# A change to a kernel

A Trainium2 kernel in raw Bass. Each change is traced through the code before it is run; then its result is given, and at the end why.

## The inputs

The reference program's inputs, by name, type and shape:

~~~text
L0_attn_query: float32 [1, 4096, 256]
L0_attn_Wq: float32 [256, 256]
L0_attn_bq: float32 [256]
L0_attn_Wk: float32 [256, 256]
L0_attn_bk: float32 [256]
L0_attn_Wv: float32 [256, 256]
L0_attn_bv: float32 [256]
L0_attn_Wo: float32 [256, 256]
L0_attn_bo: float32 [256]
L0_attn_gq: float32 [256]
L0_attn_betaq: float32 [256]
L0_attn_gk: float32 [256]
L0_attn_betak: float32 [256]
L0_attn_gv: float32 [256]
L0_attn_betav: float32 [256]
L0_attn_go: float32 [256]
L0_attn_betao: float32 [256]
L0_attn_scale: float32 []
L0_ffn_scale: float32 [256]
L0_ffn_centroids: float32 [8, 256]
L0_ffn_up_w: float32 [8, 256, 1024]
L0_ffn_down_w: float32 [8, 512, 256]
~~~

## The kernel

This version passes the check below. Parts that the changes do not touch are left out, as marked.

~~~python
from contextlib import ExitStack
import concourse.bass as bass
from concourse import mybir
ALU = mybir.AluOpType
ACT = mybir.ActivationFunctionType
AX = mybir.AxisListType
F32 = mybir.dt.float32
F32R = mybir.dt.float32r
BF16 = mybir.dt.bfloat16
I32 = mybir.dt.int32
U16 = mybir.dt.uint16
P = 128
N = 4096
D = 256
DC = D // P
NT = N // P
E = 8
HID = 512
HC = HID // P
ST = NT + E - 1
PAD = 16
CH = 4
CT = CH * P
NCH = NT // CH
YW = 3 * D + E
ROWA = 2 * D + 1
LN_EPS = 1e-5
RMS_EPS = 1e-6
G_, B_, BETA_, FS_, SCALE_ = 0, 8, 16, 24, 26
NV = 27
C_NEAR, C_TRI, C_PICK, C_SCAN, C_HEAD, C_SUM, C_END = 0, 384, 640, 896, 1024, 1152, 1280
def build(nc, x, wq, wk, wv, wo, vectors, centroids, up_w, down_w, consts, blocks, eye, out):
    with ExitStack() as ctx:
        sem = lambda name: ctx.enter_context(nc.semaphore(name))
        block_arena = [(nc.sbuf_base + 63) // 64 * 64]
        def place(name, shape, dt, at=None):
            size = 4 if dt in (F32, F32R, I32) else 2
            for n in shape[1:]:
                size *= n
            size = (size + 31) // 32 * 32
            if at is None:
                at = block_arena[0]
                block_arena[0] += size
            return nc.alloc_sbuf_tensor_at(name, shape, dt, offset=at), at
        up_sb, at_up = place("up_sb", [P, E, DC, 2 * HID], F32)
        down_sb, at_down = place("down_sb", [P, E, HC, D], F32)
        xs, _ = place("xs", [P, NT, D], F32, at=at_up)
        q_sp, _ = place("q_sp", [P, NT, D], BF16, at=at_up + 4 * NT * D)
        k_sp, _ = place("k_sp", [P, NT, D], BF16, at=at_up + 6 * NT * D)
        w_raw, _ = place("w_raw", [P, 4, DC, D], F32, at=at_down)
        diag, _ = place("diag", [P, 8, P], F32, at=at_down + 8192)
        w_cen, _ = place("w_cen", [P, DC, YW + D], F32, at=at_down + 12288)
        diag16, _ = place("diag16", [P, 3, 8, P], BF16, at=at_down + 20736)
        sgn_row, _ = place("sgn_row", [P, 4, D], F32, at=at_down + 26880)
        v_sp, at_v = place("v_sp", [P, PAD + NT + PAD, D], BF16)
        q_t, at_q = place("q_t", [P, DC, N], BF16)
        blk_tab, _ = place("blk_tab", [P, N], BF16)
        w_hi, at_w = place("w_hi", [P, DC, YW], F32R)
        w_lo, at_w2 = place("w_lo", [P, DC, YW], F32R)
        a_sp = [place(f"a_sp{k}", [P, DC, CT], F32R, at=at_w + 4096 * k)[0] for k in range(2)]
        s_out = [place(f"s_out{k}", [P, CH, D], BF16, at=at_w + 8192 + 2048 * k)[0] for k in range(2)]
        assert at_w2 + 4 * DC * YW - at_w >= 12288
        wo_hi, _ = place("wo_hi", [P, DC, D], F32R)
        wo_lo, _ = place("wo_lo", [P, DC, D], F32R)
        thr, _ = place("thr", [P, 4 * D], F32)
        fs_row, _ = place("fs_row", [P, D], F32)
        b_row, _ = place("b_row", [P, 4 * D], BF16)
        b_pick, _ = place("b_pick", [P, P], BF16)
        xn, at_xn = zip(*[place(f"xn{k}", [P, D + 2], F32) for k in range(4)])
        x_hi, at_xh = zip(*[place(f"x_hi{k}", [P, DC, P], F32R) for k in range(2)])
        x_lo, at_xl = zip(*[place(f"x_lo{k}", [P, DC, P], F32R) for k in range(2)])
        junk = [place(f"junk{k}", [P, D], BF16)[0] for k in range(4)]
        junk_v, _ = place("junk_v", [P, D], BF16)
        sq, at_sq = zip(*[place(f"sq{k}", [P, D], F32) for k in range(2)])
        cst, _ = place("cst", [P, C_END], BF16)
        ident, _ = place("ident", [P, P], F32)
        ident16, _ = place("ident16", [P, P], BF16)
        ones16, _ = place("ones16", [P, P], BF16)
        mean_w, _ = place("mean_w", [P, P], F32)
        ones32, _ = place("ones32", [P, P], F32)
        zeros16, _ = place("zeros16", [P, CT], BF16, at=at_q)
        vec_raw, _ = place("vec_raw", [NV, P], F32, at=at_q + 1024)
        vc, _ = place("vc", [P, NV], F32)
        cen_raw, _ = place("cen_raw", [E, D], F32, at=at_q + 2048)
        small, _ = place("small", [P, 128], F32)
        b16, _ = place("b16", [P, 24], BF16)
        eps4, _ = place("eps4", [P, 4, 4], F32)
        half_neg, _ = place("half_neg", [P, 4], F32)
        st6, _ = place("st6", [P, 2, 6], F32)
        mv2, _ = place("mv2", [P, 2, 2], F32)
        mv, _ = place("mv", [P, NT, 2], F32)
        pw, _ = place("pw", [P, 6, 4], F32)
        pv, _ = place("pv", [P, 4], F32)
        rstd, _ = place("rstd", [P, NT], F32)
        nmr, _ = place("nmr", [P, NT], F32)
        rms, _ = place("rms", [P, NT], F32)
        ss, _ = place("ss", [P, NT, 4], F32)
        rs, _ = place("rs", [P, NT, 4], F32)
        nx, _ = place("nx", [P, NT], F32)
        ny, _ = place("ny", [P, E], F32)
        dots, _ = place("dots", [P, NT, E], F32)
        ra, _ = place("ra", [P, NT, E], F32, at=at_xh[0])
        rb, _ = place("rb", [P, NT, E], F32, at=at_xh[1])
        hot, _ = place("hot", [P, NT, E], F32, at=at_xl[0])
        hot16, _ = place("hot16", [P, NT, E], BF16)
        eidx, _ = place("eidx", [P, E], F32)
        lev, _ = place("lev", [P, NT], F32)
        rt, _ = place("rt", [P, 4, NT], F32)
        r8, _ = place("r8", [P, 6, E], F32)
        pos, _ = place("pos", [P, NT], I32)
        ids, _ = place("ids", [P, NT], I32)
        tile_no, _ = place("tile_no", [P, ST], F32)
        tcmp, _ = place("tcmp", [1, ST, E], F32)
        tex, _ = place("tex", [1, ST], F32)
        expert, _ = place("expert", [1, ST], I32)
        none, _ = place("none", [ST, P], I32)
        slot_id, _ = place("slot_id", [P, ST], I32)
        from_id = [place(f"from_id{k}", [P, 1], I32)[0] for k in range(4)]
        to_id = [place(f"to_id{k}", [P, 1], I32)[0] for k in range(4)]
        from_n, to_n = sem("from_n"), sem("to_n")
        pool_passed, dve_passed = sem("pool_passed"), sem("dve_passed")
        sc16, _ = place("sc16", [P, D], BF16)
        sv_row, _ = place("sv_row", [P, D], F32, at=at_sq[0])
        m_f, _ = place("m_f", [P, D], F32, at=at_xl[1])
        m_hi, _ = place("m_hi", [P, D], BF16, at=at_sq[1])
        m_lo, _ = place("m_lo", [P, D], BF16, at=at_sq[1] + 2 * D)
        neg16, _ = place("neg16", [P, 2], BF16)
        thr2, _ = place("thr2", [P, 2], F32)
# ... lines 129 to 138 left out
        bank = [ctx.enter_context(nc.psum_tensor(f"bank{k}", [P, 512], F32)) for k in range(8)]
        rows_a = nc.dram_tensor("rows_a", (N, ROWA), F32, kind="Internal").ap()
        rows_s = nc.dram_tensor("rows_s", (N, D), BF16, kind="Internal").ap()
        slots = nc.dram_tensor("slots", (ST * P, 1), I32, kind="Internal").ap()
# ... lines 143 to 154 left out
        dve_n, pool_n = sem("dve_n"), sem("pool_n")
        group_n, aggr_done, norm_n, sq_done, out_n, fs_made, neg_made, rows_clear = sem("group_n"), sem("aggr_done"), sem("norm_n"), sem("sq_done"), sem("out_n"), sem("fs_made"), sem("neg_made"), sem("rows_clear")
        stats_done, rstd_done, xn_done, rms_put = sem("stats_done"), sem("rstd_done"), sem("xn_done"), sem("rms_put")
        xt_done, hi_done, lo_done = sem("xt_done"), sem("hi_done"), sem("lo_done")
        row_put = [sem(f"row_put{k}") for k in range(4)]
        qk_done, v_done, squared, qk_rs, v_rs = (sem("qk_done"), sem("v_done"), sem("squared"),
                                                     sem("qk_rs"), sem("v_rs"))
        spiked, dots_done, nx_done, st_n = sem("spiked"), sem("dots_done"), sem("nx_done"), sem("st_n")
        sums_done, qt_done, qt_kept = sem("sums_done"), sem("qt_done"), sem("qt_kept")
        hot_done, ranks_done, pos_done, none_put, id_put, ids_back = (
# ... lines 165 to 173 left out
        eht_done, eht_kept, down_done, z_done, g_done, sg_done, o_done = (
            sem("eht_done"), sem("eht_kept"), sem("down_done"), sem("z_done"), sem("g_done"), sem("sg_done"), sem("o_done"))
        def after(eng, s, count):
            if not isinstance(count, int) or count > 0:
                eng.wait_ge(s, count)
        def tile_of(buffer, t):
            return buffer[:, bass.ds(t, 1), :].rearrange("p a n -> p (a n)")
        def chain(eng, s):
            count = [0]
            def step(ins):
                count[0] += 1
                ins.then_inc(s, 1)
                eng.wait_ge(s, count[0])
            return step
        block = ctx.enter_context(nc.Block())
        @block.sync
        def _(sp):
# ... lines 191 to 197 left out
            sp.dma_start(blk_tab[:, :].bitcast(U16), blocks).then_inc(ld_b, 16)
            sp.dma_start(rows_a[:, D + 1:2 * D + 1], x).then_inc(x_copied, 16)
            sp.wait_ge(none_made, 1)
            sp.dma_start(slots.rearrange("(s p) a -> s (p a)", p=P), none[:, :]).then_inc(none_put, 16)
            sp.wait_ge(setup_done, 1)
            for e in range(0, E, 2):
                sp.dma_start(down_sb[:, e:e + 2, :, :],
                             down_w[e:e + 2].rearrange("e (c p) n -> p e c n", p=P)).then_inc(down_loaded, 16)
            sp.wait_ge(xn_done, NT)
            sp.wait_ge(stats_done, NT)
            sp.wait_ge(sums_done, NT)
# ... lines 209 to 215 left out
        def _(pe):
# ... lines 217 to 251 left out
            def transpose_x(k, i):
                t, s = k + 4 * i, k % 2
                pe.wait_ge(xn_done, t + 1)
                for c in range(DC):
                    last = pe.transpose(bank[s][:, c * P:(c + 1) * P], xn[k % 4][:, c * P:(c + 1) * P], ident[:, :])
                last.then_inc(xt_done, 1)
            def project(k, i):
                t, s = k + 4 * i, k % 2
                pe.wait_ge(lo_done, t + 1)
                after(pe, spiked, 3 * (t - 1))
                after(pe, dots_done, t - 1)
                for b, c0, c1, done in ((2 + s, 0, 2 * D, qk_done), (4 + s, 2 * D, YW, v_done)):
                    first = True
# ... lines 265 to 272 left out
            def accumulate(k, i):
                t = k + 4 * i
                pe.wait_ge(spiked, 3 * (t + 1))
                after(pe, qt_kept, t)
                for c in range(DC):
                    last = pe.transpose(bank[7][:, 64 * c:64 * c + 64].bitcast(BF16),
                                        tile_of(q_sp, t)[:, c * P:(c + 1) * P], ident16[:, :])
                last.then_inc(qt_done, 1)
                for c in range(DC):
                    pe.matmul(bank[6][:, c * P:(c + 1) * P], tile_of(k_sp, t)[:, c * P:(c + 1) * P],
                              tile_of(v_sp, t + PAD)[:, c * P:(c + 1) * P], start=False, stop=False,
                              skip_group_check=True)
                pe.matmul(bank[6][:, D:2 * D], pick[:, bass.ds(4 * t, P)], tile_of(v_sp, t + PAD),
                          start=False, stop=False, skip_group_check=True).then_inc(sums_done, 1)
            def step_a(k, i):
                if k < NT:
                    transpose_x(k, i)
                if 0 <= k - 1 < NT:
                    project(k - 1, i)
                if 0 <= k - 3 < NT:
                    accumulate(k - 3, i)
# ... lines 294 to 311 left out
            def attend(k, i):
                c = k + 2 * i
                pe.wait_ge(blk_ready, 16)
                for h in range(DC):
                    hs = slice(h * P, (h + 1) * P)
                    ps = bank[h]
                    after(pe, at_spiked, DC * (c - 1) + h + 1)
                    pe.matmul(ps[:, :], sc16[:, hs], blk_tab[:, bass.ds(c * CT, CT)], start=True, stop=False)
                    for part in (m_hi, m_lo):
                        pe.matmul(ps[:, :], part[:, hs], q_t[:, h, bass.ds(c * CT, CT)], start=False, stop=False)
                    for j in range(-1, CH + 1):
                        a, b = max(0, j - 1), min(CH, j + 2)
# ... lines 324 to 333 left out
            def project_out(k, i):
                c, s = k + 2 * i, k % 2
                pe.wait_ge(at_spiked, DC * (c + 1))
                for pair in range(2):
                    ps = bank[2 + 2 * s + pair]
                    after(pe, s_made, CH * (c - 2) + 2 * pair + 2)
                    for n in range(2):
                        tl = 2 * pair + n
# ... lines 342 to 362 left out
            def turn_rows(k, i):
                s = k + 4 * i
                pe.wait_ge(got[k % 4], 32 * (k // 4 + i + 1))
                after(pe, ext_kept, s)
                for c in range(DC):
                    last = pe.transpose(bank[4][:, c * P:(c + 1) * P], row_a[k % 4][:, c * P:(c + 1) * P], ident[:, :])
                last.then_inc(ext_done, 1)
            def turn_hidden(k, i):
                s = k + 4 * i
                pe.wait_ge(act_done, s + 1)
                after(pe, eht_kept, s)
                for c in range(HC):
                    last = pe.transpose(bank[5][:, c * P:(c + 1) * P], e_act[k % 2][:, c * P:(c + 1) * P], ident[:, :])
                last.then_inc(eht_done, 1)
            def expert_up(k, i):
                s = k + 4 * i
                e = pe.value_load(expert[0:1, bass.ds(s, 1)], min_val=0, max_val=E - 1)
                pe.wait_ge(ext_kept, s + 1)
                after(pe, act_done, s)
                w = up_sb[:, bass.ds(e, 1), :, :].rearrange("p a c n -> p (a c) n")
                for half in (1, 0):
                    for c in range(DC):
                        last = pe.matmul(bank[2 + half][:, :], e_xt[k % 2][:, c, :],
                                         w[:, c, half * HID:(half + 1) * HID], start=(c == 0), stop=(c == DC - 1))
                    last.then_inc(up_done, 1)
            def expert_down(k, i):
                s = k + 4 * i
                e = pe.value_load(expert[0:1, bass.ds(s, 1)], min_val=0, max_val=E - 1)
                pe.wait_ge(eht_kept, s + 1)
                after(pe, z_done, s - 1)
                w = down_sb[:, bass.ds(e, 1), :, :].rearrange("p a c n -> p (a c) n")
                for c in range(HC):
                    last = pe.matmul(bank[k % 2][:, 0:D], e_ht[k % 2][:, c, :], w[:, c, :],
                                     start=(c == 0), stop=(c == HC - 1))
                last.then_inc(down_done, 1)
            def step_c(k, i):
                if k < ST:
                    turn_rows(k, i)
                if 0 <= k - 2 < ST:
                    expert_down(k - 2, i)
                if 0 <= k - 1 < ST:
                    turn_hidden(k - 1, i)
                if k < ST:
                    expert_up(k, i)
            pe.wait_ge(pos_done, 2)
            pe.wait_ge(s_made, NT)
            pe.wait_ge(up_loaded, 16 * E)
            pe.wait_ge(down_loaded, 16 * E // 2)
            for k in range(4):
                step_c(k, 0)
            with pe.Fori(0, (ST - 4) // 4) as i:
                for k in range(4, 8):
                    step_c(k, i)
            for k in range(ST // 4 * 4, ST + 2):
                step_c(k, 0)
        @block.scalar
        def _(act):
            act.dma_start(cst[:, :].bitcast(U16), consts).then_inc(ld_c, 16)
            act.dma_start(ident[:, :], eye).then_inc(ld_c, 16)
            act.dma_start(vec_raw[:, :], vectors).then_inc(ld_c, 16)
            act.dma_start(cen_raw[:, :], centroids).then_inc(ld_c, 16)
            act.wait_ge(w_centred, 1)
            act.activation(w_hi[:, :, :], w_cen[:, :, 0:YW], ACT.Copy).then_inc(w_high, 1)
            act.activation(wo_hi[:, :, :], w_cen[:, :, YW:YW + D], ACT.Copy).then_inc(w_high, 1)
            def normalize(k, i):
                t = k + 4 * i
                act.wait_ge(rstd_done, k // 4 + i + 1)
                act.wait_ge(x_loaded, 16 * (k // 4 + i + 1))
                if k >= 4:
                    act.wait_ge(xt_done, t - 3)
                    act.wait_ge(nx_done, t - 3)
                    act.wait_ge(row_put[k % 4], 16 * (k // 4 + i))
                act.activation(xn[k % 4][:, 0:D], tile_of(xs, t), ACT.Identity, bias=nmr[:, bass.ds(t, 1)],
                               scale=rstd[:, bass.ds(t, 1)]).then_inc(xn_done, 1)
            def step_a(k, i):
                t, s = k + 4 * i, k % 2
                if k < NT:
                    act.wait_ge(xt_done, t + 1)
                    act.activation(x_hi[s][:, :, :], bank[s][:, 0:D].rearrange("p (c n) -> p c n", c=DC),
                                   ACT.Copy).then_inc(hi_done, 1)
                    act.wait_ge(xn_done, t + 1)
                    act.wait_ge(rms_put, t + 1)
                    act.dma_start(rows_a[bass.ds(t * P, P), 0:D + 1], xn[k % 4][:, 0:D + 1]).then_inc(row_put[k % 4], 16)
                if k + 1 < NT:
                    normalize(k + 1, i)
                if k >= 1:
                    u, su = t - 1, (k - 1) % 2
                    act.wait_ge(qk_done, u + 1)
                    for n in range(3):
                        if n == 2:
                            act.wait_ge(v_done, u + 1)
                        after(act, squared, 3 * (u - 1) + n + 1)
                        src = bank[2 + su][:, n * D:(n + 1) * D] if n < 2 else bank[4 + su][:, 0:D]
                        act.activation(junk[n][:, :], src, ACT.Square,
                                       accum_out=tile_of(ss, u)[:, n:n + 1]).then_inc(squared, 1)
            normalize(0, 0)
            for k in range(4):
                step_a(k, 0)
            with act.Fori(0, NT // 4 - 2) as i:
                for k in range(4, 8):
                    step_a(k, i)
            for k in range(NT - 4, NT + 1):
                step_a(k, 0)
            def squares_out(k, i):
                c, s = k + 2 * i, k % 2
                for pair in range(2):
                    act.wait_ge(wo_done, 2 * c + pair + 1)
                    for n in range(2):
                        m = 2 * pair + n
                        after(act, wo_sq, CH * (c - 1) + m + 1)
                        act.activation(junk[m][:, :], bank[2 + 2 * s + pair][:, n * D:(n + 1) * D], ACT.Square,
                                       accum_out=ss_out(c, m)).then_inc(wo_sq, 1)
            def put_s(k, i):
                c, s = k + 2 * i, k % 2
                act.wait_ge(s_made, CH * (c + 1))
                act.dma_start(rows_s[bass.ds(c * CT, CT), :].rearrange("(t p) n -> p t n", p=P),
                              s_out[s][:, :, :]).then_inc(s_put[s], 16)
            def ss_out(c, n):
                return ss[:, bass.ds(c * CH + n, 1), 3:4].rearrange("p a b -> p (a b)")
            squares_out(0, 0)
            for k in range(1, 3):
                squares_out(k, 0)
                put_s(k - 1, 0)
            with act.Fori(0, NCH // 2 - 2) as i:
                for k in range(3, 5):
                    squares_out(k, i)
                    put_s(k - 1, i)
            squares_out(NCH - 1, 0)
            put_s(NCH - 2, 0)
            put_s(NCH - 1, 0)
            def step_c(k, i):
                s, b = k + 4 * i, k % 2
                if k < ST:
                    act.wait_ge(ext_done, s + 1)
                    after(act, up_done, 2 * (s - 1))
                    for c in range(DC):
                        last = act.activation(e_xt[b][:, c, :], bank[4][:, c * P:(c + 1) * P], ACT.Copy,
                                              scale=vc[:, FS_ + c:FS_ + c + 1])
                    last.then_inc(ext_kept, 1)
                if k >= 2:
                    act.wait_ge(z_done, s - 1)
                    after(act, sg_done, s - 3)
                    act.activation(e_g[b][:, :], e_z[b][:, :], ACT.Silu).then_inc(g_done, 1)
                if k < ST:
                    act.wait_ge(up_done, 2 * s + 1)
                    after(act, act_done, s - 1)
                    act.activation(e_gate[b][:, :], bank[3][:, :], ACT.Silu,
                                   scale=row_a[k % 4][:, D:D + 1]).then_inc(gate_done, 1)
            for k in range(4):
# ... lines 512 to 518 left out
        def _(dve):
            V = nc.vector
# ... lines 521 to 527 left out
            def stats(k, i):
                t = k + 4 * i
                dve.wait_ge(x_loaded, 16 * (k // 4 + i + 1))
                V.bn_stats(st6[:, k % 2, :], tile_of(xs, t)).then_inc(st_n, 1)
                dve.wait_ge(st_n, t + 1)
                dve.sem_inc(dve_passed, 1)
                V.bn_aggr(mv2[:, k % 2, :], st6[:, k % 2, :]).then_inc(aggr_done, 1)
                dve.wait_ge(aggr_done, t + 1)
                V.tensor_copy(tile_of(mv, t), mv2[:, k % 2, :]).then_inc(stats_done, 1)
# ... lines 537 to 576 left out
                                                  small[:, 96 + 2 * p + c:97 + 2 * p + c], sgn_row[:, p, :],
                                                  ALU.subtract, ALU.mult)
            last.then_inc(w_centred, 1)
            dve.wait_ge(rows_made, 2)
            for h in range(2):
                V.tensor_copy(thr[:, 512 * h:512 * h + 512], bank[4 + h][:, :])
            V.tensor_tensor(diag[:, 0:2, :], eye8(ident, 2), spread(vc[:, FS_:FS_ + 2]), ALU.mult).then_inc(diag_made, 1)
            bm, bc = small[:, 104:108], small[:, 112:120]
            step(V.tensor_tensor(bm, small[:, 88:96:2], small[:, 89:96:2], ALU.add))
            step(V.tensor_tensor(bc.rearrange("p (a b) -> p a b", b=2),
                                 vc[:, B_:B_ + 8].rearrange("p (a b) -> p a b", b=2),
                                 bm.unsqueeze(2).broadcast_to([P, 4, 2]), ALU.subtract))
            step(V.tensor_tensor(bc, bc, sgn, ALU.mult))
            for part in range(3):
                step(V.tensor_copy(b16[:, 8 * part:8 * part + 8], bc))
                if part < 2:
                    step(V.tensor_tensor(bc, bc, b16[:, 8 * part:8 * part + 8], ALU.subtract))
            step(V.tensor_copy(ident16[:, :], ident[:, :]))
            for part in range(3):
                last = V.tensor_tensor(diag16[:, part, :, :], eye8(ident16, 8), spread(b16[:, 8 * part:8 * part + 8]),
                                       ALU.mult)
            last.then_inc(diag_made, 1)
            dve.wait_ge(rows_made, 3)
            V.tensor_copy(fs_row[:, :], bank[7][:, 0:D]).then_inc(fs_made, 1)
            step(V.tensor_copy(ny[:, :], bank[7][:, D:D + E]))
            dve.wait_ge(w_high, 2)
            V.tensor_tensor(w_lo[:, :, :], w_cen[:, :, 0:YW], w_hi[:, :, :].bitcast(F32), ALU.subtract)
            V.tensor_tensor(wo_lo[:, :, :], w_cen[:, :, YW:YW + D], wo_hi[:, :, :].bitcast(F32), ALU.subtract)
            dve.wait_ge(rows_made, 4)
            for h in range(2):
                last = V.tensor_copy(b_row[0:96, 512 * h:512 * h + 512], bank[4 + h][0:96, :])
            last.then_inc(setup_done, 1)
            V.memset(v_sp[:, 0:PAD, :], 0.0)
            step(V.memset(v_sp[:, PAD + NT:PAD + NT + PAD, :], 0.0))
            for k in range(8):
                stats(k, 0)
            def low_part(k, i):
                t, s = k + 4 * i, k % 2
                dve.wait_ge(hi_done, t + 1)
                V.tensor_tensor(x_lo[s][:, :, :], bank[s][:, 0:D].rearrange("p (c n) -> p c n", c=DC),
                                x_hi[s][:, :, :].bitcast(F32), ALU.subtract).then_inc(lo_done, 1)
            def spikes(k, i):
                t, s = k + 4 * i, k % 2
                dve.wait_ge(qk_rs, t + 1)
                r = tile_of(rs, t)
                V.scalar_tensor_tensor(tile_of(q_sp, t), bank[2 + s][:, 0:D], r[:, 0:1], thr[:, 0:D],
                                       ALU.mult, ALU.is_ge).then_inc(spiked, 1)
                V.scalar_tensor_tensor(tile_of(k_sp, t), bank[2 + s][:, D:2 * D], r[:, 1:2], thr[:, D:2 * D],
                                       ALU.mult, ALU.is_ge).then_inc(spiked, 1)
                dve.wait_ge(v_rs, t + 1)
                V.scalar_tensor_tensor(tile_of(v_sp, t + PAD), bank[4 + s][:, 0:D], r[:, 2:3], thr[:, 2 * D:3 * D],
                                       ALU.mult, ALU.is_ge).then_inc(spiked, 1)
                V.tensor_copy(tile_of(dots, t), bank[4 + s][:, D:D + E]).then_inc(dots_done, 1)
            def squared_norm(k, i):
                t = k + 4 * i
                dve.wait_ge(sq_done, t + 1)
                after(dve, nx_done, t)
                V.scalar_tensor_tensor(junk_v[:, :], sq[k % 2][:, :], 1.0, sq[k % 2][:, :], ALU.mult, ALU.mult,
                                       accum_out=nx[:, bass.ds(t, 1)]).then_inc(nx_done, 1)
            def keep_qt(k, i):
                t = k + 4 * i
                dve.wait_ge(qt_done, t + 1)
                V.tensor_copy(q_t[:, :, bass.ds(t * P, P)],
                              bank[7][:, 0:P].bitcast(BF16).rearrange("p (c n) -> p c n", c=DC)).then_inc(qt_kept, 1)
            def step_a(k, i, ahead):
                if k < NT:
                    low_part(k, i)
                if 0 <= k - 1 < NT:
                    spikes(k - 1, i)
                    squared_norm(k - 1, i)
                if 0 <= k - 3 < NT:
                    keep_qt(k - 3, i)
                if ahead:
                    stats(k + 8, i)
            for k in range(4):
                step_a(k, 0, True)
            with dve.Fori(0, NT // 4 - 3) as i:
                for k in range(4, 8):
                    step_a(k, i, True)
            for k in range(NT - 8, NT + 3):
                step_a(k, 0, False)
            dve.wait_ge(sums_done, NT)
            V.tensor_copy(sc16[:, :], bank[6][:, D:2 * D]).then_inc(m_done, 1)
            dve.wait_ge(sv_done, 1)
            step(V.tensor_copy(sv_row[:, :], bank[7][:, 0:D]))
            step(V.scalar_tensor_tensor(m_f[:, :], bank[6][:, 0:D], 2.0, sv_row[:, :], ALU.mult, ALU.subtract))
            step(V.tensor_tensor(m_f[:, :].rearrange("p (c n) -> p c n", c=DC),
                                 m_f[:, :].rearrange("p (c n) -> p c n", c=DC),
                                 head.unsqueeze(1).broadcast_to([P, DC, P]), ALU.mult))
            step(V.tensor_copy(m_hi[:, :], m_f[:, :]))
            V.tensor_tensor(m_lo[:, :], m_f[:, :], m_hi[:, :], ALU.subtract).then_inc(m_done, 1)
            scale = vc[:, SCALE_:SCALE_ + 1]
            dve.wait_ge(cvec_done, 1)
            step(V.tensor_scalar(thr2[:, :], bank[7][:, 0:DC], scale, 0.5, ALU.mult, ALU.mult))
            step(V.tensor_scalar(thr2[:, :], thr2[:, :], 0.5, None, ALU.add))
            over_e = lambda m: m.unsqueeze(2).broadcast_to([P, NT, E])
            over_t = lambda m: m.unsqueeze(1).broadcast_to([P, NT, E])
            A, B, HOT = ra[:, :, :], rb[:, :, :], hot[:, :, :]
            dve.wait_ge(nx_done, NT)
            dve.wait_ge(dots_done, NT)
            dve.wait_ge(tables_made, 4)
            step(V.tensor_tensor(A, dots[:, :, :], over_e(rms[:, :]), ALU.mult))
            step(V.tensor_tensor(rt[:, 0, :], nx[:, :], rms[:, :], ALU.mult))
            step(V.tensor_tensor(rt[:, 0, :], rt[:, 0, :], rms[:, :], ALU.mult))
            step(V.scalar_tensor_tensor(A, A, -2.0, over_t(ny[:, :]), ALU.mult, ALU.add))
            step(V.tensor_tensor(A, A, over_e(rt[:, 0, :]), ALU.add))
            step(V.tensor_reduce(rt[:, 1, :], A, AX.X, ALU.min))
            step(V.tensor_tensor(B, A, over_e(rt[:, 1, :]), ALU.is_equal))
            step(V.scalar_tensor_tensor(B, B, -float(E), over_t(eidx[:, :]), ALU.mult, ALU.add))
            step(V.tensor_reduce(rt[:, 1, :], B, AX.X, ALU.min))
            step(V.tensor_scalar(rt[:, 1, :], rt[:, 1, :], float(E), None, ALU.add))
            step(V.tensor_tensor(HOT, over_t(eidx[:, :]), over_e(rt[:, 1, :]), ALU.is_equal))
            V.tensor_copy(hot16[:, :, :], HOT).then_inc(hot_done, 1)
            dve.wait_ge(ranks_done, 1)
            step(V.tensor_copy(A, bank[6][:, NT * E:2 * NT * E].rearrange("p (t e) -> p t e", e=E)))
            for e in range(E):
                last = V.tensor_tensor_scan(rb[:, :, e], ones32[:, 0:NT], ra[:, :, e], 0.0, ALU.mult, ALU.add)
            step(last)
            step(V.tensor_tensor(A, B, A, ALU.subtract))
            step(V.tensor_copy(r8[:, 0, :], rb[:, NT - 1, :]))
            step(V.tensor_tensor(A, bank[6][:, 0:NT * E].rearrange("p (t e) -> p t e", e=E), A, ALU.add))
            by_e = rb[:, :, :].rearrange("p t e -> p (t e)").rearrange("p (e t) -> p e t", e=E)
            step(V.tensor_tensor(by_e, r8[:, 0, :].unsqueeze(2).broadcast_to([P, E, NT]),
                                 lev[:, :].unsqueeze(1).broadcast_to([P, E, NT]), ALU.is_gt))
            step(V.tensor_reduce(r8[:, 1, :], by_e, AX.X, ALU.add))
            step(V.tensor_tensor_scan(r8[:, 2, :], ones32[:, 0:E], r8[:, 1, :], 0.0, ALU.mult, ALU.add))
            step(V.tensor_tensor(r8[:, 3, :], r8[:, 2, :], r8[:, 1, :], ALU.subtract))
            step(V.tensor_scalar(r8[:, 3, :], r8[:, 3, :], float(P), None, ALU.mult))
            step(V.tensor_tensor(A, A, over_t(r8[:, 3, :]), ALU.add))
            step(V.tensor_tensor(A, A, HOT, ALU.mult))
            step(V.tensor_reduce(rt[:, 2, :], A, AX.X, ALU.add))
            V.tensor_copy(pos[:, :], rt[:, 2, :]).then_inc(pos_done, 1)
            step(V.tensor_tensor(tcmp[:, :, :], r8[0:1, 2, :].unsqueeze(1).broadcast_to([1, ST, E]),
                                 tile_no[0:1, :].unsqueeze(2).broadcast_to([1, ST, E]), ALU.is_le))
            step(V.tensor_reduce(tex[:, :], tcmp[:, :, :], AX.X, ALU.add))
            V.tensor_scalar(expert[:, :], tex[:, :], float(E - 1), None, ALU.min).then_inc(pos_done, 1)
            def attention_spikes(k, i):
                c, s = k + 2 * i, k % 2
                after(dve, wo_done, 2 * (c - 1))
                for h in range(DC):
                    dve.wait_ge(at_done, DC * c + h + 1)
                    V.tensor_scalar(a_sp[s][:, h, :], bank[h][:, :], scale, thr2[:, h:h + 1], ALU.mult,
                                    ALU.is_ge).then_inc(at_spiked, 1)
            def output_spikes(k, i):
                c, s = k + 2 * i, k % 2
                if k >= 2:
                    dve.wait_ge(s_put[s], 16 * (k // 2 + i))
                for pair in range(2):
                    dve.wait_ge(wo_rs, 2 * c + pair + 1)
                    for n in range(2):
                        tl = 2 * pair + n
                        V.scalar_tensor_tensor(s_out[s][:, tl, :], bank[2 + 2 * s + pair][:, n * D:(n + 1) * D],
                                               tile_of(rs, c * CH + tl)[:, 3:4], thr[:, 3 * D:4 * D],
                                               ALU.mult, ALU.is_ge).then_inc(s_made, 1)
# ... lines 731 to 739 left out
            def step_c(k, i):
                s, b = k + 4 * i, k % 2
                if 0 <= k - 2 < ST:
                    dve.wait_ge(down_done, s - 1)
                    after(dve, g_done, s - 3)
                    V.tensor_tensor(e_z[b][:, :], bank[b][:, 0:D], row_a[(k - 2) % 4][:, 0:D], ALU.add).then_inc(z_done, 1)
                if 0 <= k - 1 < ST:
                    dve.wait_ge(eht_done, s)
                    after(dve, down_done, s - 2)
                    V.tensor_copy(e_ht[1 - b][:, :, :], bank[5][:, :].rearrange("p (c n) -> p c n", c=HC)).then_inc(eht_kept, 1)
                if 0 <= k - 2 < ST:
# ... lines 751 to 757 left out
                if k < ST:
                    dve.wait_ge(gate_done, s + 1)
                    dve.wait_ge(up_done, 2 * s + 2)
                    after(dve, eht_done, s - 1)
                    V.scalar_tensor_tensor(e_act[b][:, :], bank[2][:, :], row_a[k % 4][:, D:D + 1], e_gate[b][:, :],
                                           ALU.mult, ALU.mult).then_inc(act_done, 1)
# ... lines 764 to 769 left out
                step_c(k, 0)
        @block.gpsimd
        def _(pool):
            G = nc.gpsimd
            step = chain(pool, pool_n)
            def held(s, count):
                after(pool, s, count)
                pool.sem_inc(pool_passed, 1)
            G.iota(none[:, :], [[0, P]], base=N, channel_multiplier=0).then_inc(none_made, 1)
            for n, val in enumerate((LN_EPS, RMS_EPS, D * LN_EPS, -1.0)):
                G.memset(eps4[:, n, :], val)
            step(G.memset(half_neg[:, :], -0.5))
            G.iota(ids[:, :], [[P, NT]], base=0, channel_multiplier=1).then_inc(tables_made, 1)
            G.iota(eidx[:, :], [[1, E]], base=E, channel_multiplier=0, allow_small_or_imprecise_dtypes=True).then_inc(tables_made, 1)
            G.iota(lev[:, :], [[P, NT]], base=0, channel_multiplier=0, allow_small_or_imprecise_dtypes=True).then_inc(tables_made, 1)
            G.iota(tile_no[:, :], [[1, ST]], base=0, channel_multiplier=0, allow_small_or_imprecise_dtypes=True).then_inc(tables_made, 1)
            pool.wait_ge(ld_c, 16 * 4)
            G.tensor_scalar(neg16[:, :], sum_rows[:, 0:2], -16.0, None, ALU.mult).then_inc(neg_made, 1)
            GROUP_STEPS = 6
            def group(g):
                def step(n, ins):
                    ins.then_inc(group_n, 1)
                    held(group_n, GROUP_STEPS * g + n)
                held(stats_done, 4 * (g + 1))
                m, v = (mv[:, bass.ds(4 * g, 4), n:n + 1].rearrange("p a b -> p (a b)") for n in range(2))
                into = lambda buffer: buffer[:, bass.ds(4 * g, 4)]
                t0, t1, t2, t3, t4, t5 = (pw[:, n, :] for n in range(6))
                step(1, G.tensor_tensor(t0, v, eps4[:, 0, :], ALU.add))
                step(2, G.tensor_tensor(t1, t0, half_neg[:, :], ALU.pow))
                G.tensor_copy(into(rstd), t1)
                step(3, G.tensor_tensor(t5, t1, m, ALU.mult))
                step(4, G.tensor_tensor(t2, t1, t1, ALU.mult))
                step(5, G.tensor_tensor(t3, t2, v, ALU.mult))
                step(6, G.tensor_tensor(t4, t3, eps4[:, 1, :], ALU.add))
                G.tensor_tensor(into(rms), t4, half_neg[:, :], ALU.pow)
                G.tensor_tensor(into(nmr), t5, eps4[:, 3, :], ALU.mult).then_inc(rstd_done, 1)
            def put_rms(k, i):
                t = k + 4 * i
                held(xn_done, t + 1)
                held(rstd_done, k // 4 + i + 1)
                G.tensor_copy(xn[k % 4][:, D:D + 1], rms[:, bass.ds(t, 1)]).then_inc(rms_put, 1)
            def norms(k, i):
                t = k + 4 * i
                for n, (a, b, ready) in enumerate(((0, 2, qk_rs), (2, 3, v_rs))):
                    held(squared, 3 * t + b)
                    G.tensor_tensor(pv[:, a:b], tile_of(ss, t)[:, a:b], eps4[:, 2, a:b], ALU.add).then_inc(norm_n, 1)
                    held(norm_n, 2 * t + n + 1)
                    G.tensor_tensor(tile_of(rs, t)[:, a:b], pv[:, a:b], half_neg[:, a:b], ALU.pow).then_inc(ready, 1)
            def scaled(k, i):
                t = k + 4 * i
                held(nx_done, t - 1)
                G.tensor_tensor(sq[k % 2][:, :], xn[k % 4][:, 0:D], fs_row[:, :], ALU.mult).then_inc(sq_done, 1)
            def step_a(k, i, ahead):
                if k < NT:
                    put_rms(k, i)
                if k >= 1:
                    norms(k - 1, i)
                if k < NT:
                    scaled(k, i)
                if ahead and k % 4 == 3:
                    group(k // 4 + i + 2)
            group(0)
            group(1)
            pool.wait_ge(fs_made, 1)
            for k in range(4):
                step_a(k, 0, True)
            with pool.Fori(0, NT // 4 - 3) as i:
                for k in range(4, 8):
                    step_a(k, i, True)
            for k in range(NT - 8, NT + 1):
                step_a(k, 0, False)
            def number(c0, c1):
                for t in range(c0, c1):
                    G.indirect_dma_start(slots, bass.IndirectOffsetOnAxis(ap=pos[:, t:t + 1], axis=0),
                                         ids[:, t:t + 1], None, bounds_check=ST * P - 1,
                                         oob_is_err=False).then_inc(id_put, 16)
            def norms_out(k, i):
                c = k + 2 * i
                for pair in range(2):
                    q = slice(2 * pair, 2 * pair + 2)
                    of = lambda buffer: buffer[:, bass.ds(c * CH + 2 * pair, 2), 3:4].rearrange("p a b -> p (a b)")
                    held(wo_sq, CH * c + 2 * pair + 2)
                    G.tensor_tensor(pv[:, q], of(ss), eps4[:, 2, q], ALU.add).then_inc(out_n, 1)
                    held(out_n, 2 * c + pair + 1)
                    G.tensor_tensor(of(rs), pv[:, q], half_neg[:, q], ALU.pow).then_inc(wo_rs, 1)
            for k in range(4):
                pool.wait_ge(row_put[k], 16 * NT // 4)
            pool.wait_ge(xt_done, NT)
            for k in range(4):
                G.memset(row_a[k][:, :], 0.0)
                last = G.memset(row_s[k][:, :], 0.0)
            last.then_inc(rows_clear, 1)
            pool.wait_ge(pos_done, 1)
            pool.wait_ge(none_put, 16)
            number(0, NT // 2)
            norms_out(0, 0)
            number(NT // 2, NT)
            with pool.Fori(0, (NCH - 2) // 2) as i:
                for k in range(1, 3):
                    norms_out(k, i)
            norms_out(NCH - 1, 0)
            def gather(k, i):
                s = k + 4 * i
                held(o_done, s - 3)
                G.tensor_copy(from_id[k % 4][:, :], slot_id[:, bass.ds(s, 1)]).then_inc(from_n, 1)
                held(from_n, s + 1)
                for rows, table in ((row_a, rows_a), (row_s, rows_s)):
                    G.indirect_dma_start(rows[k % 4][:, :], None, table,
                                         bass.IndirectOffsetOnAxis(ap=from_id[k % 4][:, :], axis=0),
                                         bounds_check=N - 1, oob_is_err=False).then_inc(got[k % 4], 16)
            def scatter(k, i):
                s = k + 4 * i
                if k >= 4:
                    held(sent[k % 4], 16 * (k // 4 + i))
                G.tensor_copy(to_id[k % 4][:, :], slot_id[:, bass.ds(s, 1)]).then_inc(to_n, 1)
                held(to_n, s + 1)
                held(o_done, s + 1)
                G.indirect_dma_start(out, bass.IndirectOffsetOnAxis(ap=to_id[k % 4][:, :], axis=0),
                                     e_o[k % 4][:, :], None, bounds_check=N - 1,
                                     oob_is_err=False).then_inc(sent[k % 4], 16)
# ... lines 890 to 910 left out
_NAMES = {"x": "L0_attn_query", "wq": "L0_attn_Wq", "wk": "L0_attn_Wk", "wv": "L0_attn_Wv", "wo": "L0_attn_Wo",
          "centroids": "L0_ffn_centroids", "up_w": "L0_ffn_up_w", "down_w": "L0_ffn_down_w"}
_VECTORS = ["L0_attn_gq", "L0_attn_gk", "L0_attn_gv", "L0_attn_go", "L0_attn_bq", "L0_attn_bk", "L0_attn_bv",
# ... lines 914 to 916 left out
    def bias(dist):
        n = dist + 1
        level = 12 - np.floor(np.log2(n)).astype(np.int64)
        return np.where(n >= N - 1, 0, level)
# ... lines 921 to 951 left out
    return bits(consts), bits(blocks.transpose(1, 0, 2, 3).reshape(P, N)), np.eye(P, dtype=np.float32)
def kernel(**inputs):
# ... lines 954 to 965 left out
    args = [nc.dram_tensor(f"in_{k}", arrays[k].shape, _mybir.dt.from_np(arrays[k].dtype), kind="ExternalInput").ap()
            for k in order]
    out = nc.dram_tensor("out_x", (N, D), F32, kind="ExternalOutput").ap()
# ... lines 969 to 972 left out
~~~

## The check

Each version is built for the chip and then run in the instruction-level simulator with its race detector on. The run must end, and the outputs must be finite and agree with the reference within bounds. A version can fail by a data race, a semaphore race, a deadlock, NaN or inf, wrong values, a read of memory that it has not written, or a refusal by the build. The simulator fills memory that was never written with NaN and refuses most reads of bytes that still belong to an earlier tile.

## Change 1, to the kernel above

~~~diff
--- before.py
+++ after.py
@@ -70,7 +70,6 @@
         x_hi, at_xh = zip(*[place(f"x_hi{k}", [P, DC, P], F32R) for k in range(2)])
         x_lo, at_xl = zip(*[place(f"x_lo{k}", [P, DC, P], F32R) for k in range(2)])
         junk = [place(f"junk{k}", [P, D], BF16)[0] for k in range(4)]
-        junk_v, _ = place("junk_v", [P, D], BF16)
         sq, at_sq = zip(*[place(f"sq{k}", [P, D], F32) for k in range(2)])
         cst, _ = place("cst", [P, C_END], BF16)
         ident, _ = place("ident", [P, P], F32)
@@ -440,9 +439,6 @@
                     act.wait_ge(xt_done, t + 1)
                     act.activation(x_hi[s][:, :, :], bank[s][:, 0:D].rearrange("p (c n) -> p c n", c=DC),
                                    ACT.Copy).then_inc(hi_done, 1)
-                    act.wait_ge(xn_done, t + 1)
-                    act.wait_ge(rms_put, t + 1)
-                    act.dma_start(rows_a[bass.ds(t * P, P), 0:D + 1], xn[k % 4][:, 0:D + 1]).then_inc(row_put[k % 4], 16)
                 if k + 1 < NT:
                     normalize(k + 1, i)
                 if k >= 1:
@@ -455,6 +451,13 @@
                         src = bank[2 + su][:, n * D:(n + 1) * D] if n < 2 else bank[4 + su][:, 0:D]
                         act.activation(junk[n][:, :], src, ACT.Square,
                                        accum_out=tile_of(ss, u)[:, n:n + 1]).then_inc(squared, 1)
+                    act.wait_ge(sq_done, u + 1)
+                    after(act, nx_done, u)
+                    act.activation(junk[3][:, :], sq[su][:, :], ACT.Square,
+                                   accum_out=nx[:, bass.ds(u, 1)]).then_inc(nx_done, 1)
+                    act.wait_ge(rms_put, u + 1)
+                    act.dma_start(rows_a[bass.ds(u * P, P), 0:D + 1],
+                                  xn[(k - 1) % 4][:, 0:D + 1]).then_inc(row_put[(k - 1) % 4], 16)
             normalize(0, 0)
             for k in range(4):
                 step_a(k, 0)
@@ -627,12 +630,6 @@
                 V.scalar_tensor_tensor(tile_of(v_sp, t + PAD), bank[4 + s][:, 0:D], r[:, 2:3], thr[:, 2 * D:3 * D],
                                        ALU.mult, ALU.is_ge).then_inc(spiked, 1)
                 V.tensor_copy(tile_of(dots, t), bank[4 + s][:, D:D + E]).then_inc(dots_done, 1)
-            def squared_norm(k, i):
-                t = k + 4 * i
-                dve.wait_ge(sq_done, t + 1)
-                after(dve, nx_done, t)
-                V.scalar_tensor_tensor(junk_v[:, :], sq[k % 2][:, :], 1.0, sq[k % 2][:, :], ALU.mult, ALU.mult,
-                                       accum_out=nx[:, bass.ds(t, 1)]).then_inc(nx_done, 1)
             def keep_qt(k, i):
                 t = k + 4 * i
                 dve.wait_ge(qt_done, t + 1)
@@ -643,7 +640,6 @@
                     low_part(k, i)
                 if 0 <= k - 1 < NT:
                     spikes(k - 1, i)
-                    squared_norm(k - 1, i)
                 if 0 <= k - 3 < NT:
                     keep_qt(k - 3, i)
                 if ahead:
@@ -658,6 +654,7 @@
             dve.wait_ge(sums_done, NT)
             V.tensor_copy(sc16[:, :], bank[6][:, D:2 * D]).then_inc(m_done, 1)
             dve.wait_ge(sv_done, 1)
+            dve.wait_ge(nx_done, NT)
             step(V.tensor_copy(sv_row[:, :], bank[7][:, 0:D]))
             step(V.scalar_tensor_tensor(m_f[:, :], bank[6][:, 0:D], 2.0, sv_row[:, :], ALU.mult, ALU.subtract))
             step(V.tensor_tensor(m_f[:, :].rearrange("p (c n) -> p c n", c=DC),
@@ -820,11 +817,10 @@
                 held(nx_done, t - 1)
                 G.tensor_tensor(sq[k % 2][:, :], xn[k % 4][:, 0:D], fs_row[:, :], ALU.mult).then_inc(sq_done, 1)
             def step_a(k, i, ahead):
-                if k < NT:
-                    put_rms(k, i)
                 if k >= 1:
                     norms(k - 1, i)
                 if k < NT:
+                    put_rms(k, i)
                     scaled(k, i)
                 if ahead and k % 4 == 3:
                     group(k // 4 + i + 2)
~~~

### Trace

1. The diff, hunk by hunk.
   - `junk_v` (512 bytes per partition) goes, so later buffers move down.
   - ACT `step_a`: the `rows_a` put leaves the `k < NT` part, with its waits on `xn_done` and `rms_put`.
   - ACT `step_a`, `k >= 1`: a Square of `sq[su]` into `junk[3]` with `accum_out` on `nx` (increments `nx_done`), then a wait on `rms_put` and the put for tile u.
   - DVE: `squared_norm` goes, both definition and call, with its waits on `sq_done` and `nx_done`.
   - DVE: `dve.wait_ge(nx_done, NT)` is added before `sv_row` is written.
   - Pool `step_a`: `put_rms(k)` moves behind `norms(k - 1)`.

2. Placement. Every alias printed takes its address from a returned `at_`, so `sv_row`, `m_hi` and `m_lo` follow `sq`. Lines 129 to 138 (more placements) are left out. No printed line still names `junk_v`. Space shrinks.

3. Operand legality. The Square reads SBUF F32 `[P, D]`, writes BF16 `junk[3]` and an F32 `[P, 1]` column of `nx`. That is the form of the three Squares above it, whose `accum_out` is a column of `ss`. Only the first input is in SBUF rather than PSUM, which the Trainium skill's activation tables page allows for ACTIVATE. The immediate scale and bias are defaults. The sum of squares is the same quantity as the DVE product with itself.

4. Does `sq` arrive before ACT reads it? In ACT step k, u = t-1 and the wait is `sq_done >= u + 1 = t`. Pool's `scaled` for tile t-1 is the t-th increment and writes `sq[(k-1) % 2]`, which is `sq[su]`.
   - k=1: wait 1, tile 0, `sq[0]`.
   - k=6, i=2: t=14, u=13, wait 14, `sq[1]`.
   - k=32: u=31, wait 32, `sq[1]`.

   The producer matches in each case.

5. Does Pool overwrite `sq` under the ACT read? `held(nx_done, t - 1)` before `scaled` of tile t covers tiles 0..t-2, and tile t-2 was the last in that slot. ACT increments `nx_done` on the reading instruction, so completion is what Pool sees. Safe.

6. Could the new waits close a cycle? Steady state at step k:
   - ACT waits `xt_done` t+1, normalizes t+1, does three Squares of t-1, then needs `scaled(t-1)`.
   - `scaled(t-1)` is in Pool step k-1, behind `norms(t-2)`, which needs `squared` from ACT step k-1, and `put_rms(t-1)`, which needs `xn_done` t from ACT step k-2. Its own wait is `nx_done >= t-2`, met by ACT step k-2.
   - Pool step k: `norms(t-1)` needs ACT's three Squares, which come before ACT's wait on `sq_done`; `put_rms(t)` needs `xn_done` t+1 from step k-1; `scaled(t)` needs `nx_done` t-1 from step k-1.
   - `group` at k=3 needs `stats_done` 12, from DVE step 3, which needs `qk_rs` for tile 2 (Pool step 3, before the group) and `qt_done` 1. No later ACT step is involved.

   Every edge points backwards or to an earlier line of the same step.

7. The first trips. ACT k=0 does `x_hi`, normalize(1). k=1: normalize(2), Squares of tile 0, `sq_done >= 1` (Pool step 0), no `nx_done` wait since u=0, `rms_put >= 1` (Pool step 0), put on `row_put[0]`. k=3: normalize(4) waits `xt_done` 1, `nx_done` 1, `row_put[0]` 16. The first `nx_done` and the put were both issued at k=1, so the later put does not strand normalize.

8. Is normalize in the loop still sound? At ACT step k it fills the slot of tile t-3 and waits `nx_done >= t-2`, `xt_done >= t-2` and `row_put` for all former uses. The put for tile t-3 was issued at step k-2. The three readers (PE, Pool through `sq_done` into `nx_done`, DMA) are covered. For t=10: tile 7's put at step 8, waited for at step 10 as `row_put[3] >= 32`; tiles 3 and 7 supply 32.

9. The put no longer waits on `xn_done` itself. Can the DMA read `xn` before ACT's write lands? `rms_put >= u + 1` requires Pool's `put_rms(u)`, whose copy follows `held(xn_done, u + 1)`. `xn_done` rides on the ACT write, so that write is complete before the copy runs and increments. The column D write is covered by the same semaphore. The order is transitive yet complete.

10. Pool's reorder. `scaled(k)` still follows `put_rms(k)`, whose `held(xn_done, t + 1)` guards its `xn` read. `put_rms` writes column D of a slot whose earlier put was waited for by normalize before `xn_done`. Between two `norms` calls the same instructions stand as before, only swapped.

11. Counts at the end. Puts: u=0..2 from k=1..3, u=3..26 from six loop trips, u=27..31 from k=28..32; eight per slot, 128 each, equal to Pool's `16 * NT // 4`. `nx_done` totals 32. Only ACT increments it, and the ACT wait on u counts its own earlier Squares.

12. `junk[3]` is also written by `squares_out`, m=3, where the wait on `wo_sq` for c=0 is skipped. Is tile 31's Square ordered before it? ACT waits `wo_done`; `project_out` waits `at_spiked`; DVE increments that in `attention_spikes`, issued after `dve.wait_ge(nx_done, NT)`. That new wait orders the pair. Consecutive uses inside `step_a` are separated by `after(act, nx_done, u)`.

13. `sv_row` lies on `sq[0]`, `m_hi` and `m_lo` on `sq[1]`. The reader is now ACT. The added wait for 32 stands before the first of those writes, so the last Square has finished. Pool's writes precede it through `sq_done`.

14. What did DVE lose by dropping its wait on `sq_done`? Its routing reads `nx`, `rms` and `dots` after `nx_done` NT and `dots_done` NT. `nx_done` from ACT carries Pool's chain, including `held(rstd_done, ...)`. `spikes` and `keep_qt` keep their own waits, so nothing printed leaned on the removed one.

15. Weighing. Lines 129 to 138, `accumulate`, `project` and other parts are left out in part; nothing printed depends on them differently now. The riskiest new access is ACT's read of `sq` against the later `sv_row` and `m_hi` writes, closed by `dve.wait_ge(nx_done, NT)`; next comes the put of `xn`, closed by `rms_put`. The forecast is that the version passes.

Verdict before the run: it passes the check (chance of passing: 90 in 100).

### Result

The version passed the check.

## Why change 1 passed

A near version failed with a data race:

~~~text
RaceCondition: Single-core race (core 0)
WRITE(m_hi_142) without proper synchronization with prior op READ(sq1_87) which is Activation instruction #229, but this WRITE is only synchronized with Activation instructions through #228.
Prior Instruction I-3645 : ACT Activation wait:S[nx_done]>=31 out=[dt.bfloat16@junk3_85_set:[[256, 128], [1, 256]], dt.float32@nx_112_set+31:[[32, 128], [1, 1]]] in=[dt.float32@sq1_87_set:[[256, 128], [1, 256]], 0, 1, 0] func=ActivationFunctionType.Square  update:S[nx_done]++1
Current Instruction I-4652 : DVE TensorCopy wait:S[dve_n]>=31 out=[dt.bfloat16@m_hi_142_set:[[256, 128], [1, 256]]] in=[dt.float32@m_f_141_set:[[256, 128], [1, 256]]]  update:S[dve_n]++1
~~~

From that version to this one:

~~~diff
--- before.py
+++ after.py
@@ -655,4 +655,5 @@
             V.tensor_copy(sc16[:, :], bank[6][:, D:2 * D]).then_inc(m_done, 1)
             dve.wait_ge(sv_done, 1)
+            dve.wait_ge(nx_done, NT)
             step(V.tensor_copy(sv_row[:, :], bank[7][:, 0:D]))
             step(V.scalar_tensor_tensor(m_f[:, :], bank[6][:, 0:D], 2.0, sv_row[:, :], ALU.mult, ALU.subtract))
~~~

The easiest place to break is the last use of `sq`. Before the change, DVE read `sq` itself in `squared_norm`, ahead of its own writes to `sv_row` and `m_hi`. The change moves that read to an ACT Square, while `sv_row` is still placed at `at_sq[0]` and `m_hi` and `m_lo` at `at_sq[1]`. DVE must therefore learn that ACT has finished.

Tile 31 uses `sq[1]`. Its Square follows the three Squares that feed `squared`, so what DVE learns through `qk_rs` and `v_rs` stops short of it. The new line `dve.wait_ge(nx_done, NT)` waits for all 32 Squares and stands before the first write to either `sq` buffer.

Without that line the near version failed on exactly this pair: I-3645, the Square with `wait:S[nx_done]>=31`, reads `sq1` and writes `nx` at column 31, and I-4652 writes `m_hi`. The message says the write was ordered only through ACT #228, while the read is #229. The wait on `nx_done` further down, before the routing, comes after `m_hi` is written.

The deciding rule, from the message and the code, is that a write over aliased bytes needs a wait that covers the other engine's last read.

On a chip. No chip run of this version is shown, and a pass in the simulator leaves that open.

The trace in hindsight. Step 13 decided it: the reader is now ACT, and the wait for 32 stands before the `sv_row` and `m_hi` writes. Steps 6, 7, 8 and 11 recount correctly, including `stats_done` 12, 32 for `row_put[3]` and 128 per slot. Step 15 is wrong on one point: `accumulate` is printed whole, while `project` is the one left out in part. Step 10 is wrong that the same instructions stand between two `norms` calls: between `norms(k - 1)` and `norms(k)` stood `put_rms(k + 1)`, and now `put_rms(k)` stands there. Neither slip touches the forecast.

Step 12 rests partly on the left-out lines of `project_out` that raise `wo_done`, and step 2 leaves lines 129 to 138 open. The pass settles both for the simulator, along with the deadlock question of step 6.

To carry over. When the last read of a buffer moves to another engine, look for later buffers placed at the same address, and check that their writer waits for the new reader's final increment before its first write.
